# A change to a kernel

A Trainium2 kernel in raw Bass. Each change is traced through the code before it is run; then its result is given, and at the end why.

## The inputs

From the reference program:

~~~python
kernel_name = 'mk_xattn_ffn_d1_seqx_r2_94b504'
~~~

The reference program's inputs, by name, type and shape:

~~~text
x: float32 [32, 256, 512]
ctx_1024: float32 [32, 256, 512]
mask_BxS2_bf1: bool [32, 256]
mask_BxSxS2_bk0: bool [32, 256, 256]
L0_xattn_Wq: float32 [512, 512]
L0_xattn_Wk: float32 [512, 512]
L0_xattn_Wv: float32 [512, 512]
L0_xattn_Wo: float32 [512, 512]
L0_ffn_tile_sigs: float32 [8, 32]
L0_ffn_W: float32 [8, 512, 512]
L0_ffn_b: float32 [8, 512]
~~~

## The kernel

This version passes the check below. Parts that the changes do not touch are left out, as marked.

~~~python
from contextlib import ExitStack
import numpy as np
import concourse.bass as bass
from concourse import mybir
F32 = mybir.dt.float32
F32R = mybir.dt.float32r
I32 = mybir.dt.int32
U32 = mybir.dt.uint32
U8 = mybir.dt.uint8
ALU = mybir.AluOpType
ACT = mybir.ActivationFunctionType
AX = mybir.AxisListType
P = 128
B, S, DM = 32, 256, 512
H, DH = 16, 32
KC = DM // P
HG = P // DH
BK = 64
NBLKS = S // BK
SCALE = float(DH) ** -0.5
EPS = 1e-5
BIG = 3e38
FLOOR = -1e38
TINY = 1e-30
NE, DP = 8, 32
PB = P // B
NR = (S + NE * (PB - 1)) // PB - 0
NR = 70 if NR > 70 else NR
OOB = 1 << 20
def wait_alone(eng, sem, value, passed):
    wait(eng, sem, value)
    if not isinstance(value, int):
        eng.sem_inc(passed, 1)
def wait(eng, sem, value):
    if isinstance(value, int) and value <= 0:
        return
    eng.wait_ge(sem, value)
class Drains:
    def __init__(self, lists, bank_of, signals):
        self.lists, self.bank_of, self.signals = lists, bank_of, signals
    def uses(self, names, bank):
        return self.signals * sum(bank in self.bank_of(n) for n in names)
    def before(self, kind, i, name, bank):
        names = self.lists[kind]
        first = self.uses(names[:names.index(name)], bank)
# ... lines 46 to 60 left out
A_BANK = {"PV0": 0, "OP3": 1, "K": 0, "PV1": 1, "OP0": 0, "Q0": 1, "PV2": 0, "OP1": 1, "Q1": 0, "Q2": 1,
# ... lines 62 to 68 left out
        self.groups = B // nb
        self.c = 2 * nb
        self.slots = nb * nbk
        self.nt = self.slots // 2
        self.first_block = NBLKS - nbk
        c, nt, nbk = self.c, self.nt, self.nbk
# ... lines 75 to 96 left out
        if isinstance(i, int) and i in (0, self.groups - 1):
# ... lines 98 to 104 left out
        at, name = self.output_at(i, q)
        b = a_banks(name)[0]
        return b, self.a.after(self.kind(at), at, name, b)
def kernel_program(nc, x, ctx_t, mask, pad, wq, wk, wv, wo, sigs_t, wf, bf, ident_d, route_d, pe_t, out):
    x1 = nc.dram_tensor("x1_scratch", (B * S, DM), F32, kind="Internal").ap()
    top = ExitStack()
    with top:
        def sb(name, shape, dt=F32, stack=top):
            return stack.enter_context(nc.sbuf_tensor(name, shape, dt))
        def sem(name):
            return top.enter_context(nc.semaphore(name))
        pS = top.enter_context(nc.psum_tensor("pS", [P, 2, 2 * 512], F32))
        pT = top.enter_context(nc.psum_tensor("pT", [P, 2, 512], F32))
        pA = top.enter_context(nc.psum_tensor("pA", [P, 2, 512], F32))
        ident = sb("ident", [P, P])
        neg_half = sb("neg_half", [P, 1])
        gather_rows = sb("gather_rows", [P, NR], I32)
        scatter_rows = sb("scatter_rows", [P, NR], I32)
        expert_of = sb("expert_of", [1, NR], I32)
        short_flag = sb("short_flag", [1, 1], I32)
        attn_stack = ExitStack()
        w_hi = {n: sb(f"w{n}_hi", [P, KC, DM], F32R, attn_stack) for n in "qkvo"}
        w_lo = {n: sb(f"w{n}_lo", [P, KC, DM], F32R, attn_stack) for n in "qkvo"}
        prep = ExitStack()
        w_raw = sb("w_raw", [P, 4, KC * DM], F32, prep)
        mask_early = sb("mask_early", [P, NBLKS - 1, B * 2 * BK], U8, prep)
        NROUTE = route_d.shape[1]
        route = sb("route", [P, NROUTE], F32, prep)
# ... lines 133 to 140 left out
        rows_f = sb("rows_f", [P, 2, NR], F32, prep)
        expert_f = sb("expert_f", [1, NE, NR], F32, prep)
        early = sb("early", [P, 1], F32, prep)
        early2 = sb("early2", [1, 1], F32, prep)
        o = 0
        def part(n, o=o):
            nonlocal_offset[0] += n
            return route[:, nonlocal_offset[0] - n:nonlocal_offset[0]]
        nonlocal_offset = [0]
        c_before = part(P)
        c_ones = part(P)
        c_slot = part(PB * NR)
        c_pos = part(2 * PB * P)
        c_place = part(PB * P)
        c_expert = part(NE)
        c_batch = part(1)
        c_block = part(NR)
        mask_loaded = sem("mask_loaded")
        consts_loaded = sem("consts_loaded")
        w_loaded = [sem(f"w_loaded_{n}") for n in "qkvo"]
        w_hi_ready = sem("w_hi_ready")
        w_lo_ready = sem("w_lo_ready")
        half_set = sem("half_set")
        pool_passed, dve_passed, sync_passed = sem("pool_passed"), sem("dve_passed"), sem("sync_passed")
        early_max = sem("early_max")
        early_sum = sem("early_sum")
        flag_ready = sem("flag_ready")
        rv = sem("route_vector")
        rp = sem("route_product")
        with nc.Block() as block:
            @block.sync
            def _(sp):
                sp.dma_start(mask_early[:], mask[0:NBLKS - 1].rearrange("k p b q j -> p k (b q j)")).then_inc(mask_loaded, 16)
                sp.dma_start(ident[:], ident_d).then_inc(consts_loaded, 16)
                sp.dma_start(route[:], route_d).then_inc(consts_loaded, 16)
                sp.dma_start(pe_sb[:], pe_t).then_inc(consts_loaded, 16)
                sp.dma_start(sig[:], sigs_t).then_inc(consts_loaded, 16)
                for n, w in enumerate((wq, wk, wv, wo)):
                    sp.dma_start(w_raw[:, n, :].rearrange("p (c n) -> p c n", c=KC),
                                 w.rearrange("(c p) n -> p c n", p=P)).then_inc(w_loaded[n], 16)
            @block.gpsimd
            def _(pool):
                pool.memset(neg_half[:], -0.5).then_inc(half_set, 1)
                pool.wait_ge(half_set, 1)
            @block.scalar
            def _(act):
                for n, k in enumerate("qkvo"):
                    act.wait_ge(w_loaded[n], 16)
                    act.copy(w_hi[k][:].rearrange("p c n -> p (c n)"), w_raw[:, n, :]).then_inc(w_hi_ready, 1)
                act.wait_ge(w_hi_ready, 4)
            @block.vector
            def _(dve):
                step = [0]
                def done(ins):
                    step[0] += 1
                    ins.then_inc(rv, 1)
                    dve.wait_ge(rv, step[0])
                dve.wait_ge(consts_loaded, 64)
                done(dve.tensor_scalar(sgn[:, 0, :], sig[:], 0.0, None, ALU.is_gt))
                done(dve.tensor_scalar(sgn[:, 1, :], sig[:], 0.0, None, ALU.is_lt))
                done(dve.tensor_tensor(sgn[:, 2, :], sgn[:, 0, :], sgn[:, 1, :], ALU.subtract))
                dve.wait_ge(mask_loaded, 16)
                dve.tensor_reduce(early[:], mask_early[:].rearrange("p k n -> p (k n)").bitcast(U32), AX.X, ALU.max)\
                    .then_inc(early_max, 1)
                dve.wait_ge(rp, 1)
                for h in range(2):
                    sc = pA[:, h, 0:NE]
                    done(dve.tensor_reduce(r1[:, h, 0:1], sc, AX.X, ALU.max))
                    done(dve.tensor_scalar(rt[:, h, 0, :], sc, r1[:, h, 0:1], None, ALU.is_equal))
                    done(dve.scalar_tensor_tensor(rt[:, h, 1, :], rt[:, h, 0, :], -float(NE), c_expert, ALU.mult, ALU.add))
                    done(dve.tensor_scalar(rt[:, h, 6, :], c_expert, float(NE), None, ALU.add))
                    done(dve.tensor_scalar(rt[:, h, 1, :], rt[:, h, 1, :], float(NE), None, ALU.add))
                    done(dve.tensor_reduce(r1[:, h, 1:2], rt[:, h, 1, :], AX.X, ALU.min))
                    done(dve.tensor_scalar(rt[:, h, 2, :], c_expert, r1[:, h, 1:2], None, ALU.is_equal))
                dve.wait_ge(rp, 2)
                done(dve.tensor_scalar(cnt_i[:, 0, :], pA[:, 0, 256:256 + NE], float(PB - 1), None, ALU.add))
                done(dve.tensor_scalar(cnt_i[:, 1, :], cnt_i[:, 0, :], 2, None, ALU.arith_shift_right))
                done(dve.tensor_copy(cnt[:, 0, 0:NE], cnt_i[:, 1, :]))
                done(dve.memset(cnt[:, 1, 0:1], 0.0))
                for t in range(NE):
                    done(dve.tensor_tensor(cnt[:, 1, t + 1:t + 2], cnt[:, 1, t:t + 1], cnt[:, 0, t:t + 1], ALU.add))
                for h in range(2):
                    done(dve.scalar_tensor_tensor(rt[:, h, 3, :], cnt[:, 1, 0:NE], float(PB),
                                                  pA[:, 1, 64 + 64 * h:64 + 64 * h + NE], ALU.mult, ALU.add))
                    done(dve.tensor_tensor(rt[:, h, 4, :], rt[:, h, 3, :], rt[:, h, 2, :], ALU.mult))
                    done(dve.tensor_reduce(r1[:, h, 2:3], rt[:, h, 4, :], AX.X, ALU.add))
                    done(dve.tensor_scalar(match[:, h, :], c_slot, r1[:, h, 2:3], None, ALU.is_equal))
                dve.wait_ge(rp, 3)
                done(dve.tensor_scalar(rows_f[:, 0, :], pT[:, 0, 0:NR], c_batch, None, ALU.add))
                done(dve.tensor_scalar(rows_f[:, 1, :], pT[:, 1, 0:NR], -float(OOB), float(OOB), ALU.mult, ALU.add))
                done(dve.tensor_copy(gather_rows[:], rows_f[:, 0, :]))
                done(dve.tensor_tensor(scatter_rows[:], rows_f[:, 0, :], rows_f[:, 1, :], ALU.add))
                done(dve.tensor_scalar(expert_f[0:1, 0, :], c_block[0:1, :], 0.0, None, ALU.mult))
                for t in range(1, NE):
                    done(dve.scalar_tensor_tensor(expert_f[0:1, t, :], c_block[0:1, :], cnt[0:1, 1, t:t + 1],
                                                  expert_f[0:1, t - 1, :], ALU.is_ge, ALU.add))
                done(dve.tensor_copy(expert_of[:], expert_f[0:1, NE - 1, :]))
                dve.wait_ge(early_sum, 1)
                dve.tensor_scalar(short_flag[:], pS[0:1, 0, 0:1], 0.0, None, ALU.is_equal).then_inc(flag_ready, 1)
                for n, k in enumerate("qkvo"):
                    dve.wait_ge(w_hi_ready, n + 1)
                    dve.tensor_tensor(w_lo[k][:].rearrange("p c n -> p (c n)"), w_raw[:, n, :],
                                      w_hi[k][:].rearrange("p c n -> p (c n)").bitcast(F32), ALU.subtract)\
                        .then_inc(w_lo_ready, 1)
                dve.wait_ge(w_lo_ready, 4)
                dve.wait_ge(flag_ready, 1)
            @block.tensor
            def _(pe):
                pe.wait_ge(rv, 3)
                pe.wait_ge(consts_loaded, 64)
                for h in range(2):
                    mm = pe.matmul(pA[:, h, 0:NE], pe_sb[:, h * P:(h + 1) * P], sgn[:, 2, :], start=True, stop=True)
                mm.then_inc(rp, 1)
                pe.wait_ge(early_max, 1)
                pe.matmul(pS[0:1, 0, 0:1], early[:], c_ones[:, 0:1], start=True, stop=True).then_inc(early_sum, 1)
                pe.wait_ge(rv, 17)
                oh = [rt[:, h, 2, :] for h in range(2)]
                pe.matmul(pA[:, 0, 256:256 + NE], c_ones, oh[0], start=True, stop=False)
                pe.matmul(pA[:, 0, 256:256 + NE], c_ones, oh[1], start=False, stop=True)
                pe.matmul(pA[:, 1, 64:64 + NE], c_before, oh[0], start=True, stop=True)
                pe.matmul(pA[:, 1, 128:128 + NE], c_ones, oh[0], start=True, stop=False)
                pe.matmul(pA[:, 1, 128:128 + NE], c_before, oh[1], start=False, stop=True).then_inc(rp, 1)
                pe.wait_ge(rv, 17 + 4 + NE + 8)
                for k in range(2 * PB):
                    h, i = divmod(k, PB)
                    m = match[:, h, i * NR:(i + 1) * NR]
                    pe.matmul(pT[:, 0, 0:NR], c_pos[:, (h * PB + i) * P:(h * PB + i + 1) * P], m,
                              start=(k == 0), stop=(k == 2 * PB - 1))
                for k in range(2 * PB):
                    h, i = divmod(k, PB)
                    mm = pe.matmul(pT[:, 1, 0:NR], c_place[:, i * P:(i + 1) * P], match[:, h, i * NR:(i + 1) * NR],
                                   start=(k == 0), stop=(k == 2 * PB - 1))
                mm.then_inc(rp, 1)
        prep.close()
        SHORT, FULL = Form(2, 1, 2), Form(1, NBLKS, 1)
# ... lines 276 to 301 left out
            f.y_sb = sb(f"y_{tag}", [P, 2, DM], F32, st)
            st.close()
        attn_stack.close()
        zeroed = sem("zeroed")
        x_loaded = [[sem(f"x_loaded_{d}{q}") for q in range(SHORT.c)] for d in range(2)]
        ctx_loaded = sem("ctx_loaded")
        mask_in = sem("mask_in")
# ... lines 309 to 319 left out
        k_done = sem("k_done")
        v_done = sem("v_done")
        q_done = sem("q_done")
# ... lines 323 to 339 left out
        def sync_part(sp, f):
# ... lines 341 to 357 left out
            def load_mask(g):
                b0 = first_batch(g)
                wait_alone(sp, bias_ready, g * c, sync_passed)
                for n in range(f.nbk):
                    sp.dma_start(f.mask_u8[:, :, n, :],
                                 mask[f.first_block + n, :, bass.ds(b0, f.nb)].rearrange("p b q k -> p (b q) k"))\
                        .then_inc(mask_in, 16)
                sp.dma_start(f.pad_u8[:], pad[:, bass.ds(b0, f.nb)].rearrange("p b q -> p (b q)")).then_inc(mask_in, 16)
            def store_y(i, q):
                b, count = f.output_read(i, q)
                row = sp.snap(i * (c * P) + q * P) if not isinstance(i, int) else i * c * P + q * P
                wait(sp, a_drained[b], count)
                sp.dma_start(x1[bass.ds(row, P), :], f.y_sb[:, q % 2, :]).then_inc(y_stored[q % 2], 16)
            def step(i, d, ahead=True, last=False):
                if not (isinstance(i, int) and i == 0):
                    store_y(i - 1, 3)
                    if not last:
                        load_x(i + 1, 1 - d, 3)
                if ahead:
                    load_ctx(i + 2)
                for q in range(3):
                    store_y(i, q)
                    if ahead:
                        load_x(i + 2, d, q)
                    if ahead and q == 0:
                        load_mask(i + 2)
                if last:
                    store_y(i, 3)
# ... lines 386 to 402 left out
                def group(i):
                    load_ctx(i)
                    load_mask(i)
                    for q in range(c):
                        load_x(i, 0, q)
                    for q in range(c):
                        store_y(i, q)
                group(0)
                with sp.Fori(1, f.groups) as i:
                    group(i)
            for b in range(2):
                sp.wait_ge(y_stored[b], 16 * f.groups * c // 2)
        def gpsimd_part(pool, f):
            c = f.c
# ... lines 417 to 419 left out
            def ctx_low(g):
                wait(pool, ctx_hi_ready, g + 1)
                pool.tensor_tensor(f.ctx_lo[:].rearrange("p c s k -> p s c k"), f.ctx_raw[:],
                                   f.ctx_hi[:].bitcast(F32).rearrange("p c s k -> p s c k"), ALU.subtract)\
                    .then_inc(ctx_lo_ready, 1)
            def rstd(g, q):
                n = g * c + q
                wait_alone(pool, mom_ready, n + 1, pool_passed)
                pool.tensor_scalar(f.rstd[:, q, 0:1], f.mom[:, q, 1:2], EPS, None, ALU.add).then_inc(var_ready, 1)
                pool.wait_ge(var_ready, n + 1)
                pool.tensor_tensor(f.rstd[:, q, 1:2], f.rstd[:, q, 0:1], neg_half[:], ALU.pow).then_inc(rstd_ready, 1)
                wait_alone(pool, rstd_ready, n + 1, pool_passed)
                pool.tensor_scalar(f.rstd[:, q, 2:3], f.mom[:, q, 0:1], f.rstd[:, q, 1:2], -1.0,
                                   ALU.mult, ALU.mult).then_inc(shift_ready, 1)
# ... lines 434 to 443 left out
                def step(i, d, nxt=True, ahead=True):
                    g = i + 1
                    if nxt:
                        ctx_low(g)
                        rstd(g, 2)
                        rstd(g, 3)
                        mask_bias(g, 1 - d)
                    if ahead:
                        rstd(g + 1, 0)
                        rstd(g + 1, 1)
# ... lines 454 to 466 left out
                def group(i):
                    ctx_low(i)
                    for q in range(c):
                        rstd(i, q)
                    mask_bias(i, 0)
# ... lines 472 to 519 left out
            def normalise(g, d, q):
                n = g * c + q
                wait(act, shift_ready, n + 1)
                wait(act, xt_done, n + 1 - c)
                act.activation(f.xn[:, q, :], f.x_sb[:, d, q, :], ACT.Identity, bias=f.rstd[:, q, 2:3],
                               scale=f.rstd[:, q, 1:2]).then_inc(xn_ready, 1)
# ... lines 526 to 591 left out
                def group(i):
                    ctx_high(i)
                    for q in range(c):
                        normalise(i, 0, q)
                    k_copy(i, 0)
                    v_copy(i, 0)
                    for q in range(c):
                        xt_high(i, q)
                    for m in range(KC):
                        q_copy(i, 0, m)
                    for q in range(c):
                        exps(i, q)
                        pt_copy(i, q)
                        ot_high(i, q)
# ... lines 606 to 610 left out
            def moments(g, d, q):
                n = g * c + q
                dve.wait_ge(x_loaded[d][q], (16 // f.depth) * (g - d) + 16)
                dve.bn_stats(f.stat[:, q, :], f.x_sb[:, d, q, :]).then_inc(stat_ready, 1)
                wait(dve, xn_ready, n + 1 - c)
                wait_alone(dve, stat_ready, n + 1, dve_passed)
                dve.bn_aggr(f.mom[:, q, :], f.stat[:, q, :]).then_inc(mom_ready, 1)
# ... lines 618 to 671 left out
                def step(i, d, nxt=True, ahead=True):
                    g, e = i + 1, 1 - d
                    row_sums(i, 0)
                    mask_scores(i, d, 1)
                    o_scale(i, 0)
                    if nxt:
                        xt_low(g, 0)
                        xt_low(g, 1)
                        moments(g, e, 2)
                    if not (isinstance(i, int) and i == 0):
                        residual(i - 1, e, 3)
                    ot_low(i, 0)
                    row_sums(i, 1)
                    if nxt:
                        moments(g, e, 3)
                    mask_scores(i, d, 2)
                    o_scale(i, 1)
                    if nxt:
                        xt_low(g, 2)
                        xt_low(g, 3)
                    residual(i, d, 0)
                    ot_low(i, 1)
                    row_sums(i, 2)
                    mask_scores(i, d, 3)
                    o_scale(i, 2)
                    residual(i, d, 1)
                    ot_low(i, 2)
                    if ahead:
                        moments(g + 1, d, 0)
                    row_sums(i, 3)
                    if nxt:
                        mask_scores(g, e, 0)
                    o_scale(i, 3)
                    residual(i, d, 2)
                    ot_low(i, 3)
                    if ahead:
                        moments(g + 1, d, 1)
# ... lines 709 to 724 left out
                def group(i):
                    for q in range(c):
                        moments(i, 0, q)
                    for q in range(c):
                        xt_low(i, q)
                    for q in range(c):
                        mask_scores(i, 0, q)
                        row_sums(i, q)
                        o_scale(i, q)
                        ot_low(i, q)
                        residual(i, 0, q)
# ... lines 736 to 903 left out
                def group(i, kind):
                    project_k(kind, i, i)
                    project_v(kind, i, i)
                    for q in range(c):
                        transpose_x(kind, i, i, q)
                    for m in range(KC):
                        project_q(kind, i, m)
                    for q in range(c):
                        scores(kind, i, i, 0, q)
                        transpose_p(kind, i, q)
                        weigh_v(kind, i, 0, q)
                        transpose_o(kind, i, q)
                        project_o(i, q)
# ... lines 917 to 919 left out
        with nc.Block() as block:
            def either(eng, part):
                short = eng.value_load(short_flag[0:1, 0:1], min_val=0, max_val=1)
                with eng.If(short == 1):
                    part(eng, SHORT)
                with eng.Else():
                    part(eng, FULL)
            @block.sync
            def _(sp):
                either(sp, sync_part)
            @block.gpsimd
            def _(pool):
                either(pool, gpsimd_part)
            @block.scalar
            def _(act):
                either(act, scalar_part)
            @block.vector
            def _(dve):
                either(dve, vector_part)
            @block.tensor
            def _(pe):
                either(pe, tensor_part)
        R = 4
        wf_hi = sb("wf_hi", [P, NE, KC * DM], F32R)
        wf_lo = sb("wf_lo", [P, NE, KC * DM], F32R)
        wf_raw = sb("wf_raw", [P, 2, KC * DM])
        bias_all = sb("bias_all", [P, NE, DM])
        g_row = sb("g_row", [P, R], I32)
        s_row = sb("s_row", [P, R], I32)
        xg = sb("xg", [P, R, DM])
        xb = sb("xb", [P, 2, DM])
        stat2 = sb("stat2", [P, R, 6])
        mom2 = sb("mom2", [P, R, 2])
        rstd2 = sb("rstd2", [P, R, 2])
        xn2 = sb("xn2", [P, 2, DM])
        x2_hi = sb("x2_hi", [P, 2, DM], F32R)
        x2_lo = sb("x2_lo", [P, 2, DM], F32R)
        y2 = sb("y2", [P, 2, DM])
        wf_loaded = [sem(f"wf_loaded_{b}") for b in range(2)]
        bias_loaded = sem("bias_loaded")
        wf_hi_ready = sem("wf_hi_ready")
        wf_lo_ready = sem("wf_lo_ready")
        g_row_ready = sem("g_row_ready")
        s_row_ready = sem("s_row_ready")
        gathered = [sem(f"gathered_{r}") for r in range(R)]
        stat2_ready = sem("stat2_ready")
        mom2_ready = sem("mom2_ready")
        var2_ready = sem("var2_ready")
        rstd2_ready = sem("rstd2_ready")
        xn2_ready = sem("xn2_ready")
        x2t_done = sem("x2t_done")
        x2_hi_ready = sem("x2_hi_ready")
        x2_lo_ready = sem("x2_lo_ready")
        xb_ready = sem("xb_ready")
        f_done = sem("f_done")
        y2_ready = sem("y2_ready")
        scattered = [sem(f"scattered_{r}") for r in range(R)]
        def blocks(eng, body, before, after):
            turns = (NR - before - 1) // R
            for j in range(-before, R):
                body(j, j % R)
            with eng.Fori(1, turns) as k:
                for r in range(R):
                    body(R * k + r, r)
            for j in range(R * turns, NR + after):
                body(j, j % R)
        def is_block(j):
            return not isinstance(j, int) or 0 <= j < NR
        with nc.Block() as block:
            @block.sync
            def _(sp):
                sp.dma_start(bias_all[:].rearrange("p t n -> p (t n)"),
                             bf.rearrange("(a t) n -> a (t n)", a=1).broadcast_to([P, NE * DM])).then_inc(bias_loaded, 16)
                for t in range(NE):
                    wait(sp, wf_lo_ready, t - 1)
                    sp.dma_start(wf_raw[:, t % 2, :].rearrange("p (c n) -> p c n", c=KC),
                                 wf[t].rearrange("(c p) n -> p c n", p=P)).then_inc(wf_loaded[t % 2], 16)
            @block.gpsimd
            def _(pool):
                last_row = pool.to_reg(B * S - 1)
                def gather(j, r):
                    wait(pool, xb_ready, j + 1 - R)
                    pool.tensor_copy(g_row[:, r:r + 1], gather_rows[:, bass.ds(j, 1)]).then_inc(g_row_ready, 1)
                    wait_alone(pool, g_row_ready, j + 1, pool_passed)
                    pool.indirect_dma_start(xg[:, r, :], None, x1, bass.IndirectOffsetOnAxis(ap=g_row[:, r:r + 1], axis=0))\
                        .then_inc(gathered[r], 16)
                def rstd(j, r):
                    wait_alone(pool, mom2_ready, j + 1, pool_passed)
                    pool.tensor_scalar(rstd2[:, r, 0:1], mom2[:, r, 1:2], EPS, None, ALU.add).then_inc(var2_ready, 1)
                    pool.wait_ge(var2_ready, j + 1)
                    pool.tensor_tensor(rstd2[:, r, 1:2], rstd2[:, r, 0:1], neg_half[:], ALU.pow).then_inc(rstd2_ready, 1)
                def add_bias(j, r):
                    e = pool.value_load(expert_of[0:1, bass.ds(j, 1)], min_val=0, max_val=NE - 1)
                    pool.wait_ge(xn2_ready, j + 1)
                    wait(pool, y2_ready, j - 1)
                    pool.tensor_tensor(xb[:, r % 2, :], xg[:, r, :],
                                       bias_all[:, bass.ds(e, 1), :].rearrange("p a n -> p (a n)"), ALU.add)\
                        .then_inc(xb_ready, 1)
                def scatter(j, r):
                    pool.wait_ge(y2_ready, j + 1)
                    pool.tensor_copy(s_row[:, r:r + 1], scatter_rows[:, bass.ds(j, 1)]).then_inc(s_row_ready, 1)
                    wait_alone(pool, s_row_ready, j + 1, pool_passed)
                    pool.indirect_dma_start(out, bass.IndirectOffsetOnAxis(ap=s_row[:, r:r + 1], axis=0), y2[:, r % 2, :], None,
                                            bounds_check=last_row, oob_is_err=False).then_inc(scattered[r], 16)
                def body(j, r):
                    if is_block(j - 1):
                        scatter(j - 1, (r - 1) % R)
                    if is_block(j + 1):
                        if not isinstance(j, int) or j + 1 > 0:
                            pass
                        else:
                            pool.wait_ge(bias_loaded, 16)
                        add_bias(j + 1, (r + 1) % R)
                    if is_block(j + 5):
                        gather(j + 5, (r + 5) % R)
                    if is_block(j + 3):
                        rstd(j + 3, (r + 3) % R)
                blocks(pool, body, 5, 1)
                for r in range(R):
                    pool.wait_ge(scattered[r], 16 * len(range(r, NR, R)))
            @block.scalar
            def _(act):
                for t in range(NE):
                    act.wait_ge(wf_loaded[t % 2], 16 * (t // 2 + 1))
                    act.copy(wf_hi[:, t, :], wf_raw[:, t % 2, :]).then_inc(wf_hi_ready, 1)
                def body(j, r):
                    if is_block(j + 1):
                        act.wait_ge(x2t_done, j + 2)
                        wait(act, f_done, j)
                        act.copy(x2_hi[:, (r + 1) % 2, :], pT[:, (r + 1) % 2, :]).then_inc(x2_hi_ready, 1)
                blocks(act, body, 5, 1)
            @block.vector
            def _(dve):
                for t in range(NE):
                    dve.wait_ge(wf_hi_ready, t + 1)
                    dve.tensor_tensor(wf_lo[:, t, :], wf_raw[:, t % 2, :], wf_hi[:, t, :].bitcast(F32), ALU.subtract)\
                        .then_inc(wf_lo_ready, 1)
                def low(j, r):
                    dve.wait_ge(x2_hi_ready, j + 1)
                    dve.tensor_tensor(x2_lo[:, r % 2, :], pT[:, r % 2, :], x2_hi[:, r % 2, :].bitcast(F32), ALU.subtract)\
                        .then_inc(x2_lo_ready, 1)
                def normalise(j, r):
                    dve.wait_ge(rstd2_ready, j + 1)
                    wait(dve, x2t_done, j - 1)
                    dve.tensor_scalar(xn2[:, r % 2, :], xg[:, r, :], mom2[:, r, 0:1], rstd2[:, r, 1:2],
                                      ALU.subtract, ALU.mult).then_inc(xn2_ready, 1)
                def moments(j, r):
                    dve.wait_ge(gathered[r], (j - r) * (16 // R) + 16)
                    dve.bn_stats(stat2[:, r, :], xg[:, r, :]).then_inc(stat2_ready, 1)
                    wait_alone(dve, stat2_ready, j + 1, dve_passed)
                    dve.bn_aggr(mom2[:, r, :], stat2[:, r, :]).then_inc(mom2_ready, 1)
                def finish(j, r):
                    dve.wait_ge(f_done, j + 1)
                    dve.wait_ge(xb_ready, j + 1)
                    if not isinstance(j, int) or j >= 2:
                        dve.wait_ge(scattered[(r - 2) % R], (j - 2 - (r - 2) % R) * (16 // R) + 16)
                    dve.tensor_tensor(y2[:, r % 2, :], pA[:, r % 2, :], xb[:, r % 2, :], ALU.add).then_inc(y2_ready, 1)
                def body(j, r):
                    if is_block(j + 1):
                        low(j + 1, (r + 1) % R)
                    if is_block(j + 2):
                        normalise(j + 2, (r + 2) % R)
                    if is_block(j + 3):
                        moments(j + 3, (r + 3) % R)
                    if is_block(j):
                        finish(j, r)
                blocks(dve, body, 5, 1)
            @block.tensor
            def _(pe):
                def transpose(j, r):
                    pe.wait_ge(xn2_ready, j + 1)
                    wait(pe, x2_lo_ready, j - 1)
                    for k in range(KC):
                        mm = pe.transpose(pT[:, r % 2, k * P:(k + 1) * P], xn2[:, r % 2, k * P:(k + 1) * P], ident[:])
                    mm.then_inc(x2t_done, 1)
                def product(j, r):
                    e = pe.value_load(expert_of[0:1, bass.ds(j, 1)], min_val=0, max_val=NE - 1)
                    pe.wait_ge(wf_lo_ready, e + 1)
                    wait(pe, y2_ready, j - 1)
                    pe.wait_ge(x2_lo_ready, j + 1)
                    hi, lo = x2_hi[:, r % 2, :], x2_lo[:, r % 2, :]
                    for k in range(KC):
                        for n, (a, w) in enumerate(((hi, wf_hi), (hi, wf_lo), (lo, wf_hi))):
                            mm = pe.matmul(pA[:, r % 2, :], a[:, k * P:(k + 1) * P],
                                           w[:, bass.ds(e, 1), k * DM:(k + 1) * DM].rearrange("p a n -> p (a n)"),
                                           start=(k == 0 and n == 0), stop=(k == KC - 1 and n == 2))
                    mm.then_inc(f_done, 1)
                def body(j, r):
                    if is_block(j + 1):
                        transpose(j + 1, (r + 1) % R)
                    if is_block(j):
                        product(j, r)
                blocks(pe, body, 5, 1)
def position_table():
    pos = np.arange(S, dtype=np.float32)[:, None]
    div = np.exp(np.arange(0, DP, 2, dtype=np.float32) * np.float32(-np.log(10000.0) / DP))
    ang = (pos * div).astype(np.float32)
    pe = np.zeros((S, DP), np.float32)
    pe[:, 0::2] = np.sin(ang)
    pe[:, 1::2] = np.cos(ang)
    return np.ascontiguousarray(pe.T)
def route_table():
    p = np.arange(P)
    before = (p[:, None] < p[None, :]).astype(np.float32)
# ... lines 1124 to 1130 left out
def kernel(**inputs):
# ... lines 1132 to 1153 left out
    for name, v in arrays.items():
        v = c(v)
        feeds[f"in_{name}"] = v
        args.append(nc.dram_tensor(f"in_{name}", v.shape, mybir.dt.from_np(v.dtype), kind="ExternalInput").ap())
    out = nc.dram_tensor("out_0_dram", (B * S, DM), F32, kind="ExternalOutput").ap()
# ... lines 1159 to 1162 left out
~~~

## The check

Each version is built for the chip and then run in the instruction-level simulator with its race detector on. The run must end, and the outputs must be finite and agree with the reference within bounds. A version can fail by a data race, a semaphore race, a deadlock, NaN or inf, wrong values, a read of memory that it has not written, or a refusal by the build. The simulator fills memory that was never written with NaN and refuses most reads of bytes that still belong to an earlier tile.

## Change 1, to the kernel above

~~~diff
--- before.py
+++ after.py
@@ -24,8 +24,7 @@
 TINY = 1e-30
 NE, DP = 8, 32
 PB = P // B
-NR = (S + NE * (PB - 1)) // PB - 0
-NR = 70 if NR > 70 else NR
+NR = (S + NE * (PB - 1)) // PB
 OOB = 1 << 20
 def wait_alone(eng, sem, value, passed):
     wait(eng, sem, value)
@@ -122,6 +121,8 @@
         scatter_rows = sb("scatter_rows", [P, NR], I32)
         expert_of = sb("expert_of", [1, NR], I32)
         short_flag = sb("short_flag", [1, 1], I32)
+        bias_hl = sb("bias_hl", [2 * 32, NE * DM], F32R)
+        add_rows = sb("add_rows", [2 * 32, P], F32R)
         attn_stack = ExitStack()
         w_hi = {n: sb(f"w{n}_hi", [P, KC, DM], F32R, attn_stack) for n in "qkvo"}
         w_lo = {n: sb(f"w{n}_lo", [P, KC, DM], F32R, attn_stack) for n in "qkvo"}
@@ -141,26 +142,20 @@
         rows_f = sb("rows_f", [P, 2, NR], F32, prep)
         expert_f = sb("expert_f", [1, NE, NR], F32, prep)
         early = sb("early", [P, 1], F32, prep)
-        early2 = sb("early2", [1, 1], F32, prep)
-        o = 0
-        def part(n, o=o):
-            nonlocal_offset[0] += n
-            return route[:, nonlocal_offset[0] - n:nonlocal_offset[0]]
-        nonlocal_offset = [0]
-        c_before = part(P)
-        c_ones = part(P)
-        c_slot = part(PB * NR)
-        c_pos = part(2 * PB * P)
-        c_place = part(PB * P)
-        c_expert = part(NE)
-        c_batch = part(1)
-        c_block = part(NR)
+        bias_raw = sb("bias_raw", [2 * 32, NE * DM], F32, prep)
+        ends = np.cumsum([P, P, PB * NR, 2 * PB * P, PB * P, NE, 1, NR])
+        c_before, c_ones, c_slot, c_pos, c_place, c_expert, c_batch, c_block = (
+            route[:, int(b) - n:int(b)] for b, n in zip(ends, (P, P, PB * NR, 2 * PB * P, PB * P, NE, 1, NR)))
         mask_loaded = sem("mask_loaded")
         consts_loaded = sem("consts_loaded")
         w_loaded = [sem(f"w_loaded_{n}") for n in "qkvo"]
         w_hi_ready = sem("w_hi_ready")
         w_lo_ready = sem("w_lo_ready")
         half_set = sem("half_set")
+        bias_loaded = sem("bias_loaded")
+        bias_hi_ready = sem("bias_hi_ready")
+        bias_split = sem("bias_split")
+        rows_set = sem("rows_set")
         pool_passed, dve_passed, sync_passed = sem("pool_passed"), sem("dve_passed"), sem("sync_passed")
         early_max = sem("early_max")
         early_sum = sem("early_sum")
@@ -178,9 +173,23 @@
                 for n, w in enumerate((wq, wk, wv, wo)):
                     sp.dma_start(w_raw[:, n, :].rearrange("p (c n) -> p c n", c=KC),
                                  w.rearrange("(c p) n -> p c n", p=P)).then_inc(w_loaded[n], 16)
+                sp.dma_start(bias_raw[:], bf.rearrange("(a t) n -> a (t n)", a=1).broadcast_to([2 * 32, NE * DM]))\
+                    .then_inc(bias_loaded, 16)
             @block.gpsimd
             def _(pool):
                 pool.memset(neg_half[:], -0.5).then_inc(half_set, 1)
+                pool.memset(add_rows[:].bitcast(F32), 0.0).then_inc(rows_set, 1)
+                pool.wait_ge(rows_set, 1)
+                pool.memset(add_rows[0:1, :].bitcast(F32), 1.0).then_inc(rows_set, 1)
+                pool.wait_ge(rows_set, 2)
+                pool.memset(add_rows[32:33, :].bitcast(F32), 1.0).then_inc(rows_set, 1)
+                pool.wait_ge(rows_set, 3)
+                pool.wait_ge(bias_loaded, 16)
+                pool.tensor_copy(bias_hl[:], bias_raw[:]).then_inc(bias_hi_ready, 1)
+                pool.wait_ge(bias_hi_ready, 1)
+                pool.tensor_tensor(bias_hl[32:64, :], bias_raw[32:64, :], bias_hl[32:64, :].bitcast(F32), ALU.subtract)\
+                    .then_inc(bias_split, 1)
+                pool.wait_ge(bias_split, 1)
                 pool.wait_ge(half_set, 1)
             @block.scalar
             def _(act):
@@ -302,6 +311,12 @@
             f.y_sb = sb(f"y_{tag}", [P, 2, DM], F32, st)
             st.close()
         attn_stack.close()
+        wf_lo = sb("wf_lo", [P, NE, KC * DM], F32R)
+        WO_PLACES = (3, 7)
+        wf_loaded = [sem(f"wf_loaded_{t}") for t in range(NE)]
+        def load_expert(sp, t):
+            sp.dma_start(wf_lo[:, t, :].bitcast(F32).rearrange("p (c n) -> p c n", c=KC),
+                         wf[t].rearrange("(c p) n -> p c n", p=P)).then_inc(wf_loaded[t], 16)
         zeroed = sem("zeroed")
         x_loaded = [[sem(f"x_loaded_{d}{q}") for q in range(SHORT.c)] for d in range(2)]
         ctx_loaded = sem("ctx_loaded")
@@ -368,7 +383,16 @@
                 row = sp.snap(i * (c * P) + q * P) if not isinstance(i, int) else i * c * P + q * P
                 wait(sp, a_drained[b], count)
                 sp.dma_start(x1[bass.ds(row, P), :], f.y_sb[:, q % 2, :]).then_inc(y_stored[q % 2], 16)
+            def load_experts():
+                sp.wait_ge(k_done, f.groups * f.nt)
+                sp.wait_ge(q_done, f.groups * KC)
+                sp.wait_ge(v_done, f.groups * f.nt)
+                for t in range(NE):
+                    if t not in WO_PLACES:
+                        load_expert(sp, t)
             def step(i, d, ahead=True, last=False):
+                if last:
+                    load_experts()
                 if not (isinstance(i, int) and i == 0):
                     store_y(i - 1, 3)
                     if not last:
@@ -410,6 +434,7 @@
                 group(0)
                 with sp.Fori(1, f.groups) as i:
                     group(i)
+                load_experts()
             for b in range(2):
                 sp.wait_ge(y_stored[b], 16 * f.groups * c // 2)
         def gpsimd_part(pool, f):
@@ -939,177 +964,185 @@
             @block.tensor
             def _(pe):
                 either(pe, tensor_part)
-        R = 4
+        R = 6
+        DVE_SPLITS = 6
         wf_hi = sb("wf_hi", [P, NE, KC * DM], F32R)
-        wf_lo = sb("wf_lo", [P, NE, KC * DM], F32R)
-        wf_raw = sb("wf_raw", [P, 2, KC * DM])
-        bias_all = sb("bias_all", [P, NE, DM])
         g_row = sb("g_row", [P, R], I32)
         s_row = sb("s_row", [P, R], I32)
+        eps = sb("eps", [P, 1])
         xg = sb("xg", [P, R, DM])
-        xb = sb("xb", [P, 2, DM])
         stat2 = sb("stat2", [P, R, 6])
         mom2 = sb("mom2", [P, R, 2])
         rstd2 = sb("rstd2", [P, R, 2])
         xn2 = sb("xn2", [P, 2, DM])
         x2_hi = sb("x2_hi", [P, 2, DM], F32R)
         x2_lo = sb("x2_lo", [P, 2, DM], F32R)
-        y2 = sb("y2", [P, 2, DM])
-        wf_loaded = [sem(f"wf_loaded_{b}") for b in range(2)]
-        bias_loaded = sem("bias_loaded")
+        y2 = sb("y2", [P, 3, DM])
+        eps_set = sem("eps_set")
         wf_hi_ready = sem("wf_hi_ready")
         wf_lo_ready = sem("wf_lo_ready")
+        wf_lo_pool = sem("wf_lo_pool")
         g_row_ready = sem("g_row_ready")
         s_row_ready = sem("s_row_ready")
         gathered = [sem(f"gathered_{r}") for r in range(R)]
         stat2_ready = sem("stat2_ready")
         mom2_ready = sem("mom2_ready")
-        var2_ready = sem("var2_ready")
+        root2_ready = sem("root2_ready")
         rstd2_ready = sem("rstd2_ready")
         xn2_ready = sem("xn2_ready")
         x2t_done = sem("x2t_done")
         x2_hi_ready = sem("x2_hi_ready")
         x2_lo_ready = sem("x2_lo_ready")
-        xb_ready = sem("xb_ready")
         f_done = sem("f_done")
         y2_ready = sem("y2_ready")
         scattered = [sem(f"scattered_{r}") for r in range(R)]
-        def blocks(eng, body, before, after):
-            turns = (NR - before - 1) // R
-            for j in range(-before, R):
-                body(j, j % R)
+        def at(k, n):
+            return R * k + n, n % R, k + n // R
+        def blocks(eng, body, split=None, splits=()):
+            turns = (NR - 5 - 1) // R
+            t = 0
+            for n in range(-5, R):
+                for _ in range(splits[n + 5] if n + 5 < len(splits) else 0):
+                    split(t)
+                    t += 1
+                body(0, n)
             with eng.Fori(1, turns) as k:
-                for r in range(R):
-                    body(R * k + r, r)
-            for j in range(R * turns, NR + after):
-                body(j, j % R)
-        def is_block(j):
-            return not isinstance(j, int) or 0 <= j < NR
+                for n in range(R):
+                    body(k, n)
+            for n in range(NR + 1 - R * turns):
+                body(turns, n)
+        def is_block(k, n):
+            return not isinstance(k, int) or 0 <= R * k + n < NR
+        def split_low(eng, t):
+            eng.wait_ge(wf_hi_ready, t + 1)
+            return eng.tensor_tensor(wf_lo[:, t, :], wf_lo[:, t, :].bitcast(F32), wf_hi[:, t, :].bitcast(F32), ALU.subtract)
         with nc.Block() as block:
             @block.sync
             def _(sp):
-                sp.dma_start(bias_all[:].rearrange("p t n -> p (t n)"),
-                             bf.rearrange("(a t) n -> a (t n)", a=1).broadcast_to([P, NE * DM])).then_inc(bias_loaded, 16)
-                for t in range(NE):
-                    wait(sp, wf_lo_ready, t - 1)
-                    sp.dma_start(wf_raw[:, t % 2, :].rearrange("p (c n) -> p c n", c=KC),
-                                 wf[t].rearrange("(c p) n -> p c n", p=P)).then_inc(wf_loaded[t % 2], 16)
+                for t in WO_PLACES:
+                    load_expert(sp, t)
             @block.gpsimd
             def _(pool):
                 last_row = pool.to_reg(B * S - 1)
-                def gather(j, r):
-                    wait(pool, xb_ready, j + 1 - R)
+                def gather(k, n):
+                    j, r, turn = at(k, n)
+                    wait(pool, y2_ready, j + 1 - R)
                     pool.tensor_copy(g_row[:, r:r + 1], gather_rows[:, bass.ds(j, 1)]).then_inc(g_row_ready, 1)
                     wait_alone(pool, g_row_ready, j + 1, pool_passed)
                     pool.indirect_dma_start(xg[:, r, :], None, x1, bass.IndirectOffsetOnAxis(ap=g_row[:, r:r + 1], axis=0))\
                         .then_inc(gathered[r], 16)
-                def rstd(j, r):
-                    wait_alone(pool, mom2_ready, j + 1, pool_passed)
-                    pool.tensor_scalar(rstd2[:, r, 0:1], mom2[:, r, 1:2], EPS, None, ALU.add).then_inc(var2_ready, 1)
-                    pool.wait_ge(var2_ready, j + 1)
-                    pool.tensor_tensor(rstd2[:, r, 1:2], rstd2[:, r, 0:1], neg_half[:], ALU.pow).then_inc(rstd2_ready, 1)
-                def add_bias(j, r):
-                    e = pool.value_load(expert_of[0:1, bass.ds(j, 1)], min_val=0, max_val=NE - 1)
-                    pool.wait_ge(xn2_ready, j + 1)
-                    wait(pool, y2_ready, j - 1)
-                    pool.tensor_tensor(xb[:, r % 2, :], xg[:, r, :],
-                                       bias_all[:, bass.ds(e, 1), :].rearrange("p a n -> p (a n)"), ALU.add)\
-                        .then_inc(xb_ready, 1)
-                def scatter(j, r):
+                def scatter(k, n):
+                    j, r, turn = at(k, n)
                     pool.wait_ge(y2_ready, j + 1)
                     pool.tensor_copy(s_row[:, r:r + 1], scatter_rows[:, bass.ds(j, 1)]).then_inc(s_row_ready, 1)
                     wait_alone(pool, s_row_ready, j + 1, pool_passed)
-                    pool.indirect_dma_start(out, bass.IndirectOffsetOnAxis(ap=s_row[:, r:r + 1], axis=0), y2[:, r % 2, :], None,
+                    pool.indirect_dma_start(out, bass.IndirectOffsetOnAxis(ap=s_row[:, r:r + 1], axis=0), y2[:, r % 3, :], None,
                                             bounds_check=last_row, oob_is_err=False).then_inc(scattered[r], 16)
-                def body(j, r):
-                    if is_block(j - 1):
-                        scatter(j - 1, (r - 1) % R)
-                    if is_block(j + 1):
-                        if not isinstance(j, int) or j + 1 > 0:
-                            pass
-                        else:
-                            pool.wait_ge(bias_loaded, 16)
-                        add_bias(j + 1, (r + 1) % R)
-                    if is_block(j + 5):
-                        gather(j + 5, (r + 5) % R)
-                    if is_block(j + 3):
-                        rstd(j + 3, (r + 3) % R)
-                blocks(pool, body, 5, 1)
+                def split(t):
+                    split_low(pool, DVE_SPLITS + t).then_inc(wf_lo_pool, 1)
+                def body(k, n):
+                    if is_block(k, n - 1):
+                        scatter(k, n - 1)
+                    if is_block(k, n + 5):
+                        gather(k, n + 5)
+                blocks(pool, body, split, (0, 0, 0, 0, 0, NE - DVE_SPLITS))
                 for r in range(R):
                     pool.wait_ge(scattered[r], 16 * len(range(r, NR, R)))
             @block.scalar
             def _(act):
-                for t in range(NE):
-                    act.wait_ge(wf_loaded[t % 2], 16 * (t // 2 + 1))
-                    act.copy(wf_hi[:, t, :], wf_raw[:, t % 2, :]).then_inc(wf_hi_ready, 1)
-                def body(j, r):
-                    if is_block(j + 1):
-                        act.wait_ge(x2t_done, j + 2)
-                        wait(act, f_done, j)
-                        act.copy(x2_hi[:, (r + 1) % 2, :], pT[:, (r + 1) % 2, :]).then_inc(x2_hi_ready, 1)
-                blocks(act, body, 5, 1)
+                def split(t):
+                    act.wait_ge(wf_loaded[t], 16)
+                    act.copy(wf_hi[:, t, :], wf_lo[:, t, :].bitcast(F32)).then_inc(wf_hi_ready, 1)
+                def root(k, n):
+                    j, r, turn = at(k, n)
+                    act.wait_ge(mom2_ready, j + 1)
+                    act.activation(rstd2[:, r, 0:1], mom2[:, r, 1:2], ACT.Sqrt, bias=eps[:, 0:1]).then_inc(root2_ready, 1)
+                def high(k, n):
+                    j, r, turn = at(k, n)
+                    act.wait_ge(x2t_done, j + 1)
+                    wait(act, f_done, j - 1)
+                    act.copy(x2_hi[:, r % 2, :], pT[:, r % 2, :]).then_inc(x2_hi_ready, 1)
+                def body(k, n):
+                    if is_block(k, n + 3):
+                        root(k, n + 3)
+                    if is_block(k, n + 1):
+                        high(k, n + 1)
+                act.wait_ge(eps_set, 1)
+                blocks(act, body, split, (0, 0, 3, 1, 2, 2))
             @block.vector
             def _(dve):
-                for t in range(NE):
-                    dve.wait_ge(wf_hi_ready, t + 1)
-                    dve.tensor_tensor(wf_lo[:, t, :], wf_raw[:, t % 2, :], wf_hi[:, t, :].bitcast(F32), ALU.subtract)\
-                        .then_inc(wf_lo_ready, 1)
-                def low(j, r):
+                dve.memset(eps[:], EPS).then_inc(eps_set, 1)
+                def split(t):
+                    if t < DVE_SPLITS:
+                        split_low(dve, t).then_inc(wf_lo_ready, 1)
+                    else:
+                        dve.wait_ge(wf_lo_pool, t + 1 - DVE_SPLITS)
+                        dve.sem_inc(wf_lo_ready, 1)
+                def moments(k, n):
+                    j, r, turn = at(k, n)
+                    dve.wait_ge(gathered[r], 16 * turn + 16)
+                    dve.bn_stats(stat2[:, r, :], xg[:, r, :]).then_inc(stat2_ready, 1)
+                    wait_alone(dve, stat2_ready, j + 1, dve_passed)
+                    dve.bn_aggr(mom2[:, r, :], stat2[:, r, :]).then_inc(mom2_ready, 1)
+                def normalise(k, n):
+                    j, r, turn = at(k, n)
+                    dve.wait_ge(root2_ready, j + 1)
+                    dve.reciprocal(rstd2[:, r, 1:2], rstd2[:, r, 0:1]).then_inc(rstd2_ready, 1)
+                    wait(dve, x2t_done, j - 1)
+                    dve.wait_ge(rstd2_ready, j + 1)
+                    dve.tensor_scalar(xn2[:, r % 2, :], xg[:, r, :], mom2[:, r, 0:1], rstd2[:, r, 1:2],
+                                      ALU.subtract, ALU.mult).then_inc(xn2_ready, 1)
+                def low(k, n):
+                    j, r, turn = at(k, n)
                     dve.wait_ge(x2_hi_ready, j + 1)
                     dve.tensor_tensor(x2_lo[:, r % 2, :], pT[:, r % 2, :], x2_hi[:, r % 2, :].bitcast(F32), ALU.subtract)\
                         .then_inc(x2_lo_ready, 1)
-                def normalise(j, r):
-                    dve.wait_ge(rstd2_ready, j + 1)
-                    wait(dve, x2t_done, j - 1)
-                    dve.tensor_scalar(xn2[:, r % 2, :], xg[:, r, :], mom2[:, r, 0:1], rstd2[:, r, 1:2],
-                                      ALU.subtract, ALU.mult).then_inc(xn2_ready, 1)
-                def moments(j, r):
-                    dve.wait_ge(gathered[r], (j - r) * (16 // R) + 16)
-                    dve.bn_stats(stat2[:, r, :], xg[:, r, :]).then_inc(stat2_ready, 1)
-                    wait_alone(dve, stat2_ready, j + 1, dve_passed)
-                    dve.bn_aggr(mom2[:, r, :], stat2[:, r, :]).then_inc(mom2_ready, 1)
-                def finish(j, r):
+                def finish(k, n):
+                    j, r, turn = at(k, n)
                     dve.wait_ge(f_done, j + 1)
-                    dve.wait_ge(xb_ready, j + 1)
-                    if not isinstance(j, int) or j >= 2:
-                        dve.wait_ge(scattered[(r - 2) % R], (j - 2 - (r - 2) % R) * (16 // R) + 16)
-                    dve.tensor_tensor(y2[:, r % 2, :], pA[:, r % 2, :], xb[:, r % 2, :], ALU.add).then_inc(y2_ready, 1)
-                def body(j, r):
-                    if is_block(j + 1):
-                        low(j + 1, (r + 1) % R)
-                    if is_block(j + 2):
-                        normalise(j + 2, (r + 2) % R)
-                    if is_block(j + 3):
-                        moments(j + 3, (r + 3) % R)
-                    if is_block(j):
-                        finish(j, r)
-                blocks(dve, body, 5, 1)
+                    if is_block(k, n - 3):
+                        _, r3, turn3 = at(k, n - 3)
+                        dve.wait_ge(scattered[r3], 16 * turn3 + 16)
+                    dve.tensor_tensor(y2[:, r % 3, :], pA[:, r % 2, :], xg[:, r, :], ALU.add).then_inc(y2_ready, 1)
+                def body(k, n):
+                    if is_block(k, n + 1):
+                        low(k, n + 1)
+                    if is_block(k, n + 2):
+                        normalise(k, n + 2)
+                    if is_block(k, n + 3):
+                        moments(k, n + 3)
+                    if is_block(k, n):
+                        finish(k, n)
+                blocks(dve, body, split, (0, 0, 2, 1, 1, 4))
             @block.tensor
             def _(pe):
-                def transpose(j, r):
+                def transpose(k, n):
+                    j, r, turn = at(k, n)
                     pe.wait_ge(xn2_ready, j + 1)
                     wait(pe, x2_lo_ready, j - 1)
-                    for k in range(KC):
-                        mm = pe.transpose(pT[:, r % 2, k * P:(k + 1) * P], xn2[:, r % 2, k * P:(k + 1) * P], ident[:])
+                    for c in range(KC):
+                        mm = pe.transpose(pT[:, r % 2, c * P:(c + 1) * P], xn2[:, r % 2, c * P:(c + 1) * P], ident[:])
                     mm.then_inc(x2t_done, 1)
-                def product(j, r):
+                def product(k, n):
+                    j, r, turn = at(k, n)
                     e = pe.value_load(expert_of[0:1, bass.ds(j, 1)], min_val=0, max_val=NE - 1)
                     pe.wait_ge(wf_lo_ready, e + 1)
                     wait(pe, y2_ready, j - 1)
+                    pe.matmul(pA[:, r % 2, :], add_rows[:], bias_hl[:, bass.ds(e * DM, DM)], start=True, stop=False)
                     pe.wait_ge(x2_lo_ready, j + 1)
                     hi, lo = x2_hi[:, r % 2, :], x2_lo[:, r % 2, :]
-                    for k in range(KC):
-                        for n, (a, w) in enumerate(((hi, wf_hi), (hi, wf_lo), (lo, wf_hi))):
-                            mm = pe.matmul(pA[:, r % 2, :], a[:, k * P:(k + 1) * P],
-                                           w[:, bass.ds(e, 1), k * DM:(k + 1) * DM].rearrange("p a n -> p (a n)"),
-                                           start=(k == 0 and n == 0), stop=(k == KC - 1 and n == 2))
+                    for c in range(KC):
+                        for a, w in ((hi, wf_hi), (hi, wf_lo), (lo, wf_hi)):
+                            mm = pe.matmul(pA[:, r % 2, :], a[:, c * P:(c + 1) * P],
+                                           w[:, bass.ds(e, 1), c * DM:(c + 1) * DM].rearrange("p a n -> p (a n)"),
+                                           start=False, stop=(c == KC - 1 and a is lo))
                     mm.then_inc(f_done, 1)
-                def body(j, r):
-                    if is_block(j + 1):
-                        transpose(j + 1, (r + 1) % R)
-                    if is_block(j):
-                        product(j, r)
-                blocks(pe, body, 5, 1)
+                def body(k, n):
+                    if is_block(k, n + 1):
+                        transpose(k, n + 1)
+                    if is_block(k, n):
+                        product(k, n)
+                blocks(pe, body)
 def position_table():
     pos = np.arange(S, dtype=np.float32)[:, None]
     div = np.exp(np.arange(0, DP, 2, dtype=np.float32) * np.float32(-np.log(10000.0) / DP))
~~~

### Trace

1. The diff, hunk by hunk.
 - `NR` loses its cap.
 - `bias_hl` [64, 4096] F32R and `add_rows` [64, 128] F32R join the top stack.
 - `early2` and `part` go, `bias_raw` is added to `prep`, and the route slices come from `ends`. New semaphores are `bias_hi_ready`, `bias_split` and `rows_set`; `bias_loaded` moves here from the final phase.
 - Sync loads `bias_raw`. Pool fills `add_rows` and splits the bias.
 - `wf_lo` is allocated after `attn_stack.close()`, with eight `wf_loaded` semaphores and `load_expert`.
 - `load_experts` goes into the last SHORT step and after the FULL loop.
 - Final phase: `R = 6`, `y2` has three slots, `xb`, `wf_raw` and `bias_all` go, and `eps`, `root2_ready` and `wf_lo_pool` come. `blocks` takes (k, n) and a split schedule. Scalar takes the square root, Vector the reciprocal, and TensorE adds the bias in `pA`.

2. Route slices. NR = (256 + 8·3)//4 = 70, so the removed cap changed nothing. The sizes are 128, 128, 280, 1024, 512, 8, 1, 70. The cumulative ends minus each size give the same slices as `part` did. Values agree.

3. Bias preparation. Partitions 0 to 63 of `bias_raw` are loaded and awaited by `pool.wait_ge(bias_loaded, 16)`. `tensor_copy` writes all of `bias_hl`, and `bias_hi_ready` is awaited before partitions 32 to 63 become raw minus high. `add_rows` has ones at rows 0 and 32, each memset awaited through `rows_set` 1, 2, 3. The product therefore adds row 0 (high) and row 32 (low). All operands are in SBUF, which Pool may access. Every byte read by the K = 64 matmul has a writer before the block ends.

4. `wf_lo` placement. Each expert takes 4·512·4 = 8192 bytes, so eight take 64 KiB, the size of the eight attention weights. If the stack hands back the same addresses, places 0, 1, 2 are high q, k, v; 3 is high o; 4, 5, 6 are low q, k, v; 7 is low o. `WO_PLACES = (3, 7)` leaves out exactly the two that `project_o` still reads. The others wait for `k_done`, `q_done` and `v_done`. The increments of those lie in left-out lines, so their per-group counts cannot be confirmed. In the last step no next-group projection is expected, so holding back `store_y(i - 1, 3)` shows no visible cycle.

5. Space. The final phase holds about 16.5 KiB of bias operands, 64 + 64 KiB of experts, 12 KiB `xg`, 12 KiB for `xn2`, `x2_hi`, `x2_lo`, and 6 KiB `y2`: together near 175 KiB, below the roughly 208 KiB usable. The attention total has left-out parts and cannot be formed.

6. Loop bounds. turns = (70 − 6)//6 = 10. The prologue runs n = −5..5, the loop k = 1..9 and the tail k = 10, n = 0..10, so j reaches 70 and scatter reaches 69. The largest gather inside the loop is 54 + 5 + 5 = 64. The negative case `at(k, -1)` gives r = 5, turn k − 1. Correct.

7. Slot reuse. Could gather j overwrite an `xg` slot still read? It waits for `y2_ready` ≥ j − 5, which is finish(j − 6), the last reader. `y2[:, r % 3, :]` is rewritten after `scattered` of j − 3. `s_row` slot r is rewritten after `y2_ready` ≥ j + 1, and finish(j − 3) had already waited for scatter j − 6. These hold.

8. Prologue, Scalar against Vector. The splits of Scalar are (0, 0, 3, 1, 2, 2), of Vector (0, 0, 2, 1, 1, 4). Each body runs after its splits.
 - n = −3: Scalar copies experts 0, 1, 2, then `root(0)` waits for `mom2_ready` ≥ 1. Vector splits 0 and 1, then runs `moments(0)`. mom2_ready = 1.
 - n = −2: Scalar copies expert 3, then `root(1)` waits for 2. Vector splits 2, runs `normalise(0)` (root2_ready ≥ 1, available), then `moments(1)`. mom2_ready = 2. TensorE transposes block 0 at n = −1, so x2t_done = 1.
 - n = −1: Scalar copies experts 4 and 5, then its body runs `root(k, n + 3)`, that is `root(2)`, with `act.wait_ge(mom2_ready, j + 1)` = 3, and only afterwards `high(k, n + 1)` = `high(0)`. Vector splits 3, then runs `low(0)` with `dve.wait_ge(x2_hi_ready, j + 1)` = 1, then `normalise(1)`, then `moments(2)`.

9. Does another increment satisfy either wait at n = −1? `mom2_ready` is raised only by `bn_aggr` in `moments`; blocks 0 and 1 have raised it to 2, and the third comes after `low(0)` on Vector. `x2_hi_ready` is raised only by the copy in `high`; it is 0, and the first raise comes after `root(2)` on Scalar. Each sequencer stops at its wait and does not pass it. So `root(2)` waits for `moments(2)`, behind `low(0)`, which waits for `high(0)`, behind `root(2)`. The cycle does not depend on timing or data, and it stands in the prologue of either form.

10. Did the old order have this cycle? There the square root chain ran on Pool, and Scalar's body held only the `x2_hi` copy, so Scalar never waited for moments. Moving `root` to Scalar ahead of `high` made the edge.

11. A second suspicion: Vector's `dve.sem_inc(wf_lo_ready, 1)` for experts 6 and 7. It is issued after the split of expert 5 with no wait on that split. The Trainium skill's PSUM page says a sequencer-only increment can fire while an earlier engine instruction is still in flight. Count 6 could therefore come before expert 5's low part is written, while `pe.wait_ge(wf_lo_ready, e + 1)` trusts it. Those increments are in Vector's splits at n = 0, after its body at n = −1, so the stuck `low(0)` keeps them from being reached.

12. Weighing. The Scalar and Vector cycle is certain on every schedule and comes before the possible semaphore race on `wf_lo_ready`. The unseen `k_done`, `q_done` and `v_done` counts and the attention space total remain small uncertainties. The forecast is that the run stops in the final block's prologue, Scalar waiting for `mom2_ready` 3 and Vector for `x2_hi_ready` 1.

Verdict before the run: it deadlocks (chance of passing: 3 in 100).

### Result

The version deadlocked.

~~~text
DeadlockException: Deadlock detected!
simulate(): machine quiescent with 30 timeline(s) still parked — deadlock:
  core 0 I-5937: parked on SemWait { wait: SyncWait { sync_type: semaphore, id: 175, ant_name: Some("wf_hi_ready"), wait_mode: sem_ge_imm, wait_value: Some(7), wait_reg: None }, receive_overhead_ns: 35 }
  core 0 I-6248: parked on SemWait { wait: SyncWait { sync_type: semaphore, id: 187, ant_name: Some("mom2_ready"), wait_mode: sem_ge_imm, wait_value: Some(3), wait_reg: None }, receive_overhead_ns: 8 }
[cut]
~~~

## Trying a fix

Step 9 found this fault. The printed `mom2_ready` 3 is Scalar's wait in `root(2)`. `wf_hi_ready` 7 is Pool's `split_low` for expert 6, behind that stall. The Vector wait falls in the cut text. `high` must precede `root`; step 11's uncovered increment also needs its own wait.

~~~diff
--- before.py
+++ after.py
@@ -1064,8 +1064,8 @@
                     act.copy(x2_hi[:, r % 2, :], pT[:, r % 2, :]).then_inc(x2_hi_ready, 1)
                 def body(k, n):
+                    if is_block(k, n + 1):
+                        high(k, n + 1)
                     if is_block(k, n + 3):
                         root(k, n + 3)
-                    if is_block(k, n + 1):
-                        high(k, n + 1)
                 act.wait_ge(eps_set, 1)
                 blocks(act, body, split, (0, 0, 3, 1, 2, 2))
@@ -1078,4 +1078,5 @@
                     else:
                         dve.wait_ge(wf_lo_pool, t + 1 - DVE_SPLITS)
+                        dve.wait_ge(wf_lo_ready, t)
                         dve.sem_inc(wf_lo_ready, 1)
                 def moments(k, n):
~~~

At n = -1 `high(0)` needs only `transpose(0)`, so `low(0)`, `normalise(1)`, `moments(2)` and then `root(2)` proceed; later turns repeat that order. Scalar finishes eight splits before `high(2)` needs `f_done` 1. The added waits ask for 6 and 7, counts already issued by Vector, and close the early signal of expert 5. The remaining risk is a hidden race in the final phase or in the reused `wf_lo` space; passing is likely. Chance of passing: 86 in 100.

The patched version passed the check.

The run confirms that the swap ends the deadlock; the patched version was not run on a chip. It cures the fault and gives up no order that could have run: on Vector `moments(k, n + 3)` comes after `low(k, n + 1)`, so `root(k, n + 3)` could never finish before `high(k, n + 1)`. "`high` must precede `root`" is too strong: `moments` ahead of `low` on Vector would break the cycle too. No run proves the need of the added `dve.wait_ge(wf_lo_ready, t)`.

## Why change 1 failed

The rule is that each engine meets its waits in program order, so a wait for a later block must not stand ahead of an increment that the engine raising the awaited count needs first. Before change 1 the root chain ran on Pool and Scalar's body held only the `x2_hi` copy. A chip would hang too, since the hang page of the Trainium skill names unsatisfiable semaphore waits as a cause. The chip case is not run.

The trace in hindsight. The forecast was right and for the right cause. Steps 8 and 9 decided it and hold. Step 4 rested on left-out lines for the increments of `k_done`, `q_done` and `v_done` and on an expectation about the last step; step 5 left the attention space unformed. The patched version keeps those lines and passes, so both doubts are settled for this check. As to the second suspicion, in step 11: the first run stopped before that increment, and the patched version adds a wait ahead of it.

To carry over. When a stage moves to another engine inside a software pipeline, list the waits and increments of each engine's body in order for the prologue trips and for one turn of the loop. Check that no wait stands ahead of an increment that the producing engine needs, directly or through another engine, before it raises the awaited count.
